# A change to a kernel

A Trainium2 kernel in raw Bass. Each change is traced through the code before it is run; then its result is given, and at the end why.

## The inputs

From the reference program:

~~~python
kernel_name = 'mk_adj_preln_d2_adj_64_4e852f'
_drawn_inputs = setup_inputs
def setup_inputs(seed: int = 0):
    np.random.seed(seed)
    _w = jnp.asarray
    def _rec_inputs():
        import jax
        import jax.numpy as jnp
        _gk = jax.random.key(seed)
        x = -0.000929 + 1 * jax.random.normal(jax.random.fold_in(_gk, 1), (8192, 64), jnp.float32)
        _a = jax.random.bernoulli(jax.random.fold_in(_gk, 2), 0.000488281, (8192, 8192))
        _a = jnp.logical_or(_a, jnp.swapaxes(_a, -1, -2))
        _a = jnp.logical_or(_a, jnp.eye(8192, dtype=bool))
        adj = _a.astype(jnp.int32)
        return x, adj
    x, adj = _rec_inputs()
    def _L0_gnn_setup():
        import jax, jax.numpy as jnp
        import numpy as np
        N = 16384
        D = 64
        key = jax.random.key(seed)
        kx, ka = jax.random.split(key)
        x = jax.random.normal(kx, (N, D), dtype=jnp.float32)
        adj = jax.random.randint(ka, (N, N), 0, 2, dtype=jnp.int32)
        return {'x': x, 'adj': adj}
    _L0_gnn_all = _L0_gnn_setup()
    _L0_gnn_in = {k: v for k, v in _L0_gnn_all.items() if k in ()}
    del _L0_gnn_all
    def _L1_gnn_setup():
        import jax, jax.numpy as jnp
        import numpy as np
        N = 12288
        IN_C = 64
        OUT_C = 64
        NEG_INF = -1000000000.0
        key = jax.random.key(seed)
        k1, k2, k3, k4 = jax.random.split(key, 4)
        x = jax.random.normal(k1, (N, IN_C), dtype=jnp.float32)
        edge_index = jax.random.randint(k2, (N, N), 0, 2, dtype=jnp.int32)
        weight_w = jax.random.normal(k3, (IN_C, OUT_C), dtype=jnp.float32) * (1.0 / np.sqrt(IN_C))
        weight_a = jax.random.normal(k4, (2 * OUT_C, 1), dtype=jnp.float32) * (1.0 / np.sqrt(OUT_C))
        bias = jnp.zeros((OUT_C,), dtype=jnp.float32)
        return {'x': x, 'edge_index': edge_index, 'weight_w': weight_w, 'weight_a': weight_a, 'bias': bias}
    _L1_gnn_all = _L1_gnn_setup()
    _L1_gnn_in = {k: v for k, v in _L1_gnn_all.items() if k in ('weight_w', 'weight_a', 'bias', )}
    del _L1_gnn_all
    return {
        "x": x,
        "adj": adj,
        "L1_gnn_weight_w": _L1_gnn_in["weight_w"],
        "L1_gnn_weight_a": _L1_gnn_in["weight_a"],
        "L1_gnn_bias": _L1_gnn_in["bias"],
    }
def setup_inputs(seed=0):
    import zlib
    import numpy as np
    out = dict(_drawn_inputs(seed))
    spreads = {'L1_gnn_bias': (0.0, 0.405)}
    factors = {'L1_gnn_weight_a': 2.908}
    for name, (base, spread) in spreads.items():
        noise = np.random.default_rng([zlib.crc32(name.encode()), seed]).standard_normal(out[name].shape)
        drawn = base * np.exp(spread * noise) if base else spread * noise
        out[name] = jnp.asarray(drawn.astype(out[name].dtype))
    for name, factor in factors.items():
        out[name] = (out[name] * factor).astype(out[name].dtype)
    return out
~~~

## The kernel

This version passes the check below. Parts that the changes do not touch are left out, as marked.

~~~python
import concourse.bass as bass
import concourse.mybir as mybir
from contextlib import ExitStack
F32 = mybir.dt.float32
BF16 = mybir.dt.bfloat16
FP8 = mybir.dt.float8e4
I32 = mybir.dt.int32
I8 = mybir.dt.int8
U8 = mybir.dt.uint8
U16 = mybir.dt.uint16
U32 = mybir.dt.uint32
ALU = mybir.AluOpType
# ... lines 13 to 23 left out
):
    N, D = x.shape
    P = 128
    T = N // P
    HALF = T // 2
    SUP = 4
    NS = T // SUP
    W4 = P // 8
    W1 = P // 16
    DE = D + 1
    SUPW = SUP * P
    CT = 16
    NCH = T // CT
    NE = 8
    T0 = CT // SUP + 1
# ... lines 39 to 41 left out
    KB = 1024
    HEAD = 4
    def done(k):
        return k + HEAD
    ctx = ExitStack()
    with ctx:
        def sb(name, shape, dt):
            return ctx.enter_context(nc.sbuf_tensor(name, shape, dt))
        def sem(name):
            return ctx.enter_context(nc.semaphore(name))
        words = sb("words", [P, NS, T, SUP, W1 // 2], U32)
        g_flat = sb("gparts", [P, T * 2 * 3 * DE], BF16)
        gparts = g_flat[:, :].rearrange("p (t g c d) -> p t g c d", t=T, g=2, c=3)
        arena = sb("arena", [P, 88 * KB], U8)
        ident = sb("ident", [P, P], F32)
        ones = sb("ones", [P, P], F32)
        pack4 = sb("pack4", [P, W4], BF16)
        s_col = sb("s_col", [P, T], F32)
        d_col = sb("d_col", [P, T], F32)
        w_cat = sb("w_cat", [D, D + 2], F32)
        wh_mean = sb("wh_mean", [P, D], F32)
        bias_b = sb("bias_b", [P, D], F32)
        flag = sb("flag", [P, 1], I32)
        d_abs = sb("d_abs", [P, 2], F32)
# ... lines 66 to 72 stand in the diff
                  (("act", nc.scalar), ("dve", nc.vector), ("pe", nc.tensor), ("pool", nc.gpsimd))}
        def region(lo, size, dt):
            return arena[:, lo:lo + size].bitcast(dt)
        QUART = N // 4
        adj_in = region(0, 32 * KB, I32).rearrange("p (s n) -> p s n", s=4)
        clamped_adj = region(32 * KB, 8 * KB, FP8).rearrange("p (s t i) -> p s t i", s=2, t=HALF)
# ... lines 79 to 85 stand in the diff
            return region(lo, SD, F32).rearrange("p (b d) -> p b d", b=SUP)
        base_sup, x1_sup = super_rows(79 * KB), super_rows(80 * KB)
        h1, square = super_rows(81 * KB), super_rows(82 * KB)
        h1_t = region(83 * KB, 2 * KB, F32)[0:D]
        wh = region(85 * KB, SUP * DE * 4, F32).rearrange("p (b d) -> p b d", b=SUP)
        wh_sum = super_rows(86 * KB + 64)
        small = region(87 * KB + 64, 8 * SUP * 4, F32).rearrange("p (k b) -> p k b", k=8)
        s_row = sb("s_row_sb", [1, SUPW], F32)
        g_full = sb("g_full", [P, 2, SUP, DE], F32)
        w_t = region(87 * KB + 256, D * 4, F32)[0:D]
        a_two = region(87 * KB + 512, 8, F32)[0:D]
        exps = region(87 * KB + 576, 2 * SUP * 4, F32).rearrange("p (g b) -> p g b", g=2)
        early = g_flat[:, :].bitcast(F32)
        HD = HALF * D
        x_all = early[:, 0:2 * HD].rearrange("p (k t d) -> p k t d", k=2, t=HALF)
        h_all = early[:, 2 * HD:4 * HD].rearrange("p (k t d) -> p k t d", k=2, t=HALF)
        sq_all = [early[:, 4 * HD:5 * HD].rearrange("p (t d) -> p t d", t=HALF),
                  words[:, NS - 2:NS, :, :, :].rearrange("p s t b w -> p (s t b w)").bitcast(F32).rearrange(
                      "p (t d) -> p t d", t=HALF)]
        st_all = early[:, 5 * HD:5 * HD + 8 * HALF].rearrange("p (h k t) -> p h k t", h=2, k=4)
        edges = region(0, 16 * KB, U8).rearrange("p (s t i) -> p s t i", s=2, t=CT)
        low = region(16 * KB, 16 * KB, U8).rearrange("p (s t i) -> p s t i", s=2, t=CT)
        sign = region(32 * KB, 8 * KB, I8).rearrange("p (s t i) -> p s t i", s=2, t=CT // 2)
        sums = region(52 * KB, SUP * 2 * DE * 4, F32).rearrange("p (b g d) -> p b g d", b=SUP, g=2)
        s_rows = region(40 * KB, 4 * KB, F32).rearrange("p (s i) -> p s i", s=2)
        x1_back = region(59 * KB, 2 * KB, F32).rearrange("p (s b d) -> p s b d", s=2, b=SUP)
        factors = region(61 * KB, 2 * T * 4, F32).rearrange("p (t g) -> p t g", g=2)
        partial_back = region(54 * KB + 256, SUP * 2 * DE * 4 * 2, F32).rearrange("p (s n) -> p s n", s=2)
        assert T0 + NE <= NS - 3 and NE % 2 == 0
        def unfilled(sup):
            return words[:, sup, :, :, :].rearrange("p t b w -> p (t b w)").bitcast(U8).rearrange(
                "p (t i) -> p t i", t=CT)
# ... lines 118 to 122 left out
        pair_sums = tail[:, 12 * DE:16 * DE].rearrange("p (n d) -> p n d", n=4)
# ... lines 124 to 128 left out
        s_rows_all = region(50 * KB, 32 * KB, F32)
        row_max = region(26 * KB, P * 4, F32)
        m_diag = region(27 * KB, P * 4, F32)
        m_cols = region(28 * KB, 4 * 4, F32)
        out1 = region(29 * KB, DE * 4, F32)
        tmp = region(30 * KB, T * 4, F32)
        x1_all = region(32 * KB, 16 * KB, F32).rearrange("p (t d) -> p t d", t=T)
# ... lines 136 to 142 left out
        def wait_apart(eng, s, value):
            eng.wait_ge(s, value)
            eng.sem_inc(waited[eng.engine], 1)
        class Chain:
            def __init__(self, eng, s, wait=None):
                self.eng, self.sem, self.n = eng, s, 0
                self.wait = wait or (lambda e, s, value: e.wait_ge(s, value))
            def link(self, ins):
                ins.then_inc(self.sem, 1)
                self.n = self.n + 1
                self.wait(self.eng, self.sem, self.n)
        def inverse_root(link, inv, var, t):
            link(nc.vector.reciprocal(inv, inv))
            link(nc.vector.tensor_tensor(t, inv, inv, ALU.mult))
            link(nc.vector.tensor_tensor(t, t, var, ALU.mult))
            link(nc.vector.tensor_scalar(t, t, -0.5, 1.5, ALU.mult, ALU.add))
            link(nc.vector.tensor_tensor(inv, inv, t, ALU.mult))
# ... lines 160 to 166 stand in the diff
        ln_mean, rest_ready = sem("ln_mean"), sem("rest_ready")
        h_ready = [sem("h_ready0"), sem("h_ready1")]
        w_in, wt_ready, wt_copied = sem("w_in"), sem("wt_ready"), sem("wt_copied")
        wa_ready, w_cat_ready = sem("wa_ready"), sem("w_cat_ready")
        centred, var_ready, dev_ready, h1_ready = sem("centred"), sem("var_ready"), sem("dev_ready"), sem("h1_ready")
        turned, h1_t_ready, projected = sem("turned"), sem("h1_t_ready"), sem("projected")
        s_copied, wh_copied, exp_ready, g_built = sem("s_copied"), sem("wh_copied"), sem("exp_ready"), sem("g_built")
        base_ready, base_stored = [sem("base_ready0"), sem("base_ready1")], sem("base_stored")
        base_in = [sem(f"base_in{b}") for b in range(SUP)]
        x1_stored, wh_stored, s_stored = sem("x1_stored"), sem("wh_stored"), sem("s_stored")
        d_abs_ready, d_all_ready, mean_sum_ready, mean_ready = (
            sem("d_abs_ready"), sem("d_all_ready"), sem("mean_sum_ready"), sem("mean_ready"))
        NB = SUP
        TURNS = T // NB
        def turns(eng, body, between=None):
            body(0)
            with eng.Fori(1, T0) as turn:
                body(turn)
            with eng.Fori(T0, T0 + NE) as turn:
                body(turn, [(turn - T0, j) for j in range(2)])
            if between:
                between()
            with eng.Fori(T0 + NE, TURNS - 1) as turn:
# ... lines 190 to 196 stand in the diff
            return isinstance(turn, int) and turn == TURNS - 1
        signs_ready, low_ready, masks_ready = sem("signs_ready"), sem("low_ready"), sem("masks_ready")
        chunk_done, first_copied, sums_ready = sem("chunk_done"), sem("first_copied"), sem("sums_ready")
        rows_out, out_done, l1_v = sem("rows_out"), sem("out_done"), sem("l1_v")
        edges_ready, biased = sem("edges_ready"), sem("biased")
        gen_v, gen_turned, gen_mdiag, gen_m = sem("gen_v"), sem("gen_turned"), sem("gen_mdiag"), sem("gen_m")
        gen_max, gen_z, gen_exp, gen_e, gen_sum = (
            sem("gen_max"), sem("gen_z"), sem("gen_exp"), sem("gen_e"), sem("gen_sum"))
        gen_rows = sem("gen_rows")
        s_in, x1_in = [sem("s_in0"), sem("s_in1")], [sem("x1_in0"), sem("x1_in1")]
        gen_in, factors_in, factors_ready = sem("gen_in"), sem("factors_in"), sem("factors_ready")
        pair_s_in, pair_signs, pair_edges_ready, pair_low_ready, pair_masks = (
            sem("pair_s_in"), sem("pair_signs"), sem("pair_edges"), sem("pair_low"), sem("pair_masks"))
        pair_done, pair_copied, pair_chain, pair_added, pair_stored = (
            sem("pair_done"), sem("pair_copied"), sem("pair_chain"), sem("pair_added"), sem("pair_stored"))
        partial_in, mean_taken = [sem("partial_in0"), sem("partial_in1")], sem("mean_taken")
        HC = CT // 2
        NH = 2 * NCH
        def order(s, par, c, lo):
            if lo:
                return s * (NCH - 1) + c - 1, (par * (NCH - 1) + c - 1) % 2
            return s * NCH + c - NE, (c + NE) % 2
        def load_s(sp, s, par):
            sp.dma_start(s_rows[:, par, :], s_sups[s].broadcast_to([P, SUPW])).then_inc(s_in[par], 16)
        def signs(act, s, par, h, lo):
# ... lines 222 to 224 left out
            wait_apart(act, low_ready, done(v * 2 + h % 2 + 1 - 2))
# ... lines 226 to 243 left out
        def split(dve, s, par, h, lo):
# ... lines 245 to 252 left out
            nc.vector.tensor_tensor(l16, e16, g16, ALU.bitwise_and).then_inc(low_ready, 1)
            dve.wait_ge(low_ready, done(u + 1))
            nc.vector.tensor_tensor(e16, e16, l16, ALU.bitwise_xor).then_inc(masks_ready, 1)
# ... lines 256 to 259 left out
        def multiply1(pe, s, par, h, lo):
            v, slot = order(s, par, h // 2, lo)
            wait_apart(pe, masks_ready, done(v * 2 + h % 2 + 1))
            for k in range(HC):
                tt = h * HC + k
                for b in range(SUP):
                    for g, m in ((0, edges), (1, low)):
                        last = nc.tensor.matmul(
                            psum[:, 4 * par + b, g * 3 * DE:(g + 1) * 3 * DE],
                            m[:, slot, (h % 2) * HC + k, b * P:(b + 1) * P].bitcast(FP8),
                            gparts[:, tt, g, :, :].rearrange("p c d -> p (c d)"),
                            start=(tt == lo * CT and g == 0), stop=(tt == T - 1), skip_group_check=True)
            if h % 2 == 1:
                last.then_inc(chunk_done, 1)
        with nc.Block() as block:
            @block.sync
            def _(sp):
                for k in range(2):
                    sp.dma_start(x_all[:, k], x_rows[:, k * HALF:(k + 1) * HALF, :]).then_inc(x_in[k], 16)
                def body(turn, pairs=()):
                    if pairs:
                        sup, j = pairs[0]
                        sp.wait_ge(s_stored, pairs[-1][0] * 16 + 32)
                        sp.wait_ge(pair_signs, done(sup * 2 + j))
                    for n, (sup, j) in enumerate(pairs):
                        sp.dma_start(pair_s[:, n, :], s_pairs[sup, j].broadcast_to([P, 2 * P])
                                     ).then_inc(pair_s_in, 16)
                    for m in range(4 * NB):
                        sp.wait_ge(clamped, done(turn * (4 * NB) + m + 1 - 4))
                        sp.dma_start(adj_in[:, m % 4, :],
                                     adj_rows[turn * NB + m // 4, :, (m % 4) * QUART:(m % 4 + 1) * QUART]
# ... lines 291 to 304 stand in the diff
                def norm_early(stage, k):
                    dst, square_k = h_all[:, k], sq_all[k]
                    mean, inv, var, t = (st_all[:, k, n, :] for n in range(4))
                    parts = h_parts[:, k * HALF:(k + 1) * HALF]
                    def over_d(v):
                        return v.unsqueeze(2).broadcast_to([P, HALF, D])
# ... lines 311 to 334 left out
                def clamp(turn, r):
                    n = turn * (2 * NB) + r
                    wait_apart(dve, packed, done(n + 1 - 2))
                    for q in range(2):
                        wait_apart(dve, adj_landed[2 * (r % 2) + q], (turn * NB + (r // 2 + 1)) * 16)
                        nc.vector.tensor_scalar(
                            clamped_adj[:, r % 2, q * HALF // 2:(q + 1) * HALF // 2, :].rearrange("p t i -> p (t i)"),
                            adj_in[:, 2 * (r % 2) + q, :],
                            0.0, 2.0, ALU.max, ALU.min, saturate=False).then_inc(clamped, 1)
                def unpack(turn, r):
# ... lines 345 to 371 stand in the diff
                def centre(sup):
                    dve.wait_ge(sum_added, done(sup * SUP + SUP))
                    dve.wait_ge(turned, done(sup))
                    dve.wait_ge(v_chain, chain.n)
                    link(nc.vector.tensor_reduce(out=mean, in_=x1_sup, axis=AXX, op=ALU.add))
                    link(nc.vector.tensor_scalar(mean, mean, 1.0 / D, None, ALU.mult))
                    nc.vector.tensor_tensor(h1, x1_sup, over_d(mean), ALU.subtract).then_inc(centred, 1)
                    dve.wait_ge(centred, done(sup + 1))
# ... lines 380 to 382 left out
                def scale(sup):
                    dve.wait_ge(v_chain, chain.n)
# ... lines 385 to 388 left out
                def take_wh(sup):
                    dve.wait_ge(projected, done(sup + 1))
                    dve.wait_ge(g_built, done(sup))
                    dve.wait_ge(wh_stored, sup * 16 + 16)
                    got = psum[:, 7, 0:SUP * (D + 2)].rearrange("p (k n) -> p k n", k=SUP)
# ... lines 394 to 396 left out
                    nc.vector.tensor_scalar(d4, got[:, :, D + 1], SAFE, None, ALU.min).then_inc(wh_copied, 1)
                nc.vector.memset(wh[:, :, D:DE], 1.0)
                for stage, k in ((0, 0), (0, 1), (1, 0)):
                    norm_early(stage, k)
                clamp(0, 0)
                for stage, k in ((2, 0), (1, 1)):
# ... lines 403 to 409 stand in the diff
                        chain.n = turn * LINKS + (count[0] - LINKS)
                    elif turn:
                        chain.n = count[0] + (TURNS - 2) * LINKS
                    for r in range(2 * NB):
                        if r < 2 * NB - 1:
                            if not (first(turn) and r == 0):
                                clamp(turn, r + 1)
# ... lines 417 to 422 stand in the diff
                            if r == 3:
                                take_turned_weights()
                            if r == 6:
                                take_w_a()
                        elif r == 1:
                            centre(turn - 1)
                        elif r == 2:
                            scale(turn - 1)
                        elif r == 5:
                            take_wh(turn - 1)
                        for n, (sup, j) in enumerate(pairs):
# ... lines 434 to 437 left out
                    if first(turn):
                        count[0] = chain.n
                e16 = pair_edges.rearrange("p t i -> p (t i)").bitcast(U16)
                l16 = pair_low.rearrange("p t i -> p (t i)").bitcast(U16)
                def spread_pair(sup, j):
                    dve.wait_ge(pair_done, done(sup * 2 + j))
                    e_view = e16.rearrange("p (t b m w) -> p t b m w", b=2, m=8, w=W1)
                    w_pair = words[:, sup, 0:CT, 2 * j:2 * j + 2, :].bitcast(U16)
                    spread(dve, [e_view[:, :, :, m, :] for m in range(8)], w_pair).then_inc(pair_edges_ready, 1)
                def split_pair(sup, j):
# ... lines 448 to 451 left out
                    nc.vector.tensor_tensor(l16, e16, g16, ALU.bitwise_and).then_inc(pair_low_ready, 1)
                    dve.wait_ge(pair_low_ready, done(u + 1))
                    nc.vector.tensor_tensor(e16, e16, l16, ALU.bitwise_xor).then_inc(pair_masks, 1)
                def between():
                    dve.wait_ge(pair_done, done(2 * NE))
                def take_turned_weights():
                    dve.wait_ge(wt_ready, 1)
                    nc.vector.tensor_copy(w_t, psum[0:D, 6, 0:D]).then_inc(wt_copied, 1)
                def take_w_a():
                    dve.wait_ge(wa_ready, 1)
                    nc.vector.tensor_copy(w_cat[:, D:D + 2], psum[0:D, 7, 0:2]).then_inc(w_cat_ready, 1)
# ... lines 463 to 471 left out
                dve.wait_ge(wh_copied, done(NS))
                link(nc.vector.tensor_reduce(out=d_abs[:, 0:1], in_=d_col[:, :], axis=AXX, op=ALU.max,
                                             apply_absolute_value=True))
                dve.sem_inc(d_abs_ready, 1)
# ... lines 476 to 478 left out
                dve.wait_ge(g_built, done(NS))
                link(nc.vector.tensor_reduce(out=square[:, 0, :], in_=wh_sum.rearrange("p b d -> p d b"),
                                             axis=AXX, op=ALU.add))
                dve.sem_inc(mean_sum_ready, 1)
# ... lines 483 to 486 left out
                nc.vector.tensor_scalar(wh_mean[:, :], psum[:, 6, 0:D], 1.0 / N, None, ALU.mult).then_inc(mean_taken, 1)
# ... lines 488 to 492 left out
            def _(pe):
                pe.wait_ge(consts_ready, 1)
                for s in (packed, multiplied, turned, projected, chunk_done, pair_done):
                    pe.sem_inc(s, HEAD)
                def pack(turn, r):
                    n = turn * (2 * NB) + r
                    pe.wait_ge(clamped, done(n * 2 + 2))
                    wait_apart(pe, evacuated, done(n + 1 - 2))
# ... lines 501 to 504 left out
                def multiply(turn, r):
                    n = turn * (2 * NB) + r
                    bank = 4 + (r // 2) % 2
                    if r % 2 == 0:
                        pe.wait_ge(sum_copied, done(turn * NB + r // 2 + 1 - 2))
                    wait_apart(pe, unpacked, done(n + 1))
                    m8 = mask0[:, r % 2, :, :].bitcast(FP8)
                    for t in range(HALF):
                        tt = (r % 2) * HALF + t
                        last = nc.tensor.matmul(psum[:, bank, 0:3 * D], m8[:, t, :],
                                                h_parts[:, tt, :, :].rearrange("p c d -> p (c d)"),
                                                start=(tt == 0), stop=(tt == T - 1))
                    last.then_inc(multiplied, 1)
                def turn_h(sup):
                    pe.wait_ge(s_copied, done(sup))
                    wait_apart(pe, h1_ready, sup + 1)
                    for k in range(SUP):
                        last = nc.tensor.transpose(psum[0:D, 6, k * P:(k + 1) * P], h1[:, k, :], ident[:, :])
                    last.then_inc(turned, 1)
                def project(sup):
                    pe.wait_ge(wh_copied, done(sup))
                    pe.wait_ge(w_cat_ready, 1)
                    wait_apart(pe, h1_t_ready, done(sup + 1))
                    nc.tensor.matmul(psum[0:1, 6, :], w_cat[:, D:D + 1], h1_t, start=True, stop=True)
                    for k in range(SUP):
                        last = nc.tensor.matmul(psum[:, 7, k * (D + 2):(k + 1) * (D + 2)],
                                                h1_t[:, k * P:(k + 1) * P], w_cat[:, :], start=True, stop=True)
                    last.then_inc(projected, 1)
                def turn_weights():
                    pe.wait_ge(w_in, 48)
                    pe.wait_ge(consts_ready, 2)
                    nc.tensor.transpose(psum[0:D, 6, 0:D], w_cat[:, 0:D], ident[0:D, 0:D]).then_inc(wt_ready, 1)
                def project_a():
                    pe.wait_ge(wt_copied, 1)
                    nc.tensor.matmul(psum[0:D, 7, 0:2], w_t, a_two, start=True, stop=True).then_inc(wa_ready, 1)
                def multiply_pair(sup, j, half):
# ... lines 541 to 546 stand in the diff
                            for g, m in ((0, pair_edges), (1, pair_low)):
                                last = nc.tensor.matmul(
                                    psum[:, 2 + b, g * 3 * DE:(g + 1) * 3 * DE],
                                    m[:, t, b * P:(b + 1) * P].bitcast(FP8),
                                    gparts[:, t, g, :, :].rearrange("p c d -> p (c d)"),
                                    start=(t == 0 and g == 0), stop=(t == CT - 1), skip_group_check=True)
                    if half == 1:
                        last.then_inc(pair_done, 1)
                def body(turn, pairs=()):
                    for r in range(2 * NB):
                        pair_products(pairs, r)
                        if r < 2 * NB - 1:
                            pack(turn, r + 1)
                        elif not last_turn(turn):
                            pack(turn + 1, 0)
                        if first(turn) and r < 2:
                            pe.wait_ge(h_ready[r], 1)
                        multiply(turn, r)
                        if first(turn):
# ... lines 566 to 573 left out
                def pair_products(pairs, r):
                    for n, (sup, j) in enumerate(pairs):
                        for half in range(2):
                            if r == MULTIPLY_AT[n][half]:
# ... lines 578 to 596 left out
            def _(act):
                for s in (evacuated, sum_copied, dev_ready, h1_t_ready, s_copied, exp_ready, signs_ready, first_copied,
                          pair_signs, pair_copied):
                    act.sem_inc(s, HEAD)
                act.sem_inc(s_stored, 16)
                act.sem_inc(wh_stored, 16)
                act.sem_inc(pair_stored, 16)
# ... lines 604 to 606 left out
                act.dma_start(bias_b[:, :], bias.rearrange("(a d) -> a d", a=1).broadcast_to([P, D])).then_inc(w_in, 16)
                def store_base():
                    for k in range(2):
                        act.wait_ge(base_ready[k], 1)
                        act.dma_start(base_dram[k * HALF:(k + 1) * HALF].rearrange("t q d -> q t d"), x_all[:, k]
                                      ).then_inc(base_stored, 16)
                def load_base(turn, b):
                    act.dma_start(base_sup[:, b, :], base_dram[turn * NB + b]).then_inc(base_in[b], 16)
                def norm_early(stage, k):
                    parts = h_parts[:, k * HALF:(k + 1) * HALF]
# ... lines 617 to 623 left out
                        nc.scalar.activation(st_all[:, k, 1, :], st_all[:, k, 2, :], ACT.Sqrt).then_inc(ln_a[k], 1)
                    elif stage == 2:
                        nc.scalar.activation(parts[:, :, 0, :], h_all[:, k], ACT.Copy).then_inc(ln_a[k], 1)
                    else:
                        nc.scalar.activation(parts[:, :, 1, :], sq_all[k], ACT.Copy).then_inc(ln_a[k], 1)
# ... lines 629 to 637 stand in the diff
                    act.wait_ge(sum_added, done(b + 1 - 2))
                    nc.scalar.activation(l0_sum[:, (r // 2) % 2, :, :].rearrange("p c d -> p (c d)"),
                                         psum[:, 4 + (r // 2) % 2, 0:3 * D], ACT.Copy, scale=0.5
                                         ).then_inc(sum_copied, 1)
                def store_x1(sup):
# ... lines 643 to 647 left out
                def copy_turned(sup):
                    act.wait_ge(turned, done(sup + 1))
                    act.wait_ge(projected, done(sup))
                    nc.scalar.activation(h1_t, psum[0:D, 6, :], ACT.Copy).then_inc(h1_t_ready, 1)
                def copy_s(sup):
                    act.wait_ge(projected, done(sup + 1))
                    act.wait_ge(s_stored, sup * 16 + 16)
                    nc.scalar.activation(s_row[:, :], psum[0:1, 6, :], ACT.Copy).then_inc(s_copied, 1)
                    act.wait_ge(s_copied, done(sup + 1))
                    act.dma_start(s_sups[sup], s_row[:, :]).then_inc(s_stored, 16)
                def take_exps(sup):
                    act.wait_ge(wh_copied, done(sup + 1))
                    act.wait_ge(g_built, done(sup))
                    nc.scalar.activation(exps[:, 0, :], small[:, 4, :], ACT.Exp)
                    nc.scalar.activation(exps[:, 1, :], small[:, 4, :], ACT.Exp, scale=SLOPE).then_inc(exp_ready, 1)
                    act.dma_start(wh_sups[sup], wh[:, :, 0:D]).then_inc(wh_stored, 16)
                def sign_pair(pairs, n, half):
                    sup, j = pairs[n]
                    if half == 0 and n == 0:
                        wait_apart(act, pair_s_in, (sup * 2 + j + len(pairs)) * 16)
                    if half == 0:
                        wait_apart(act, pair_low_ready, done(sup * 2 + j + 1 - 2))
                    for t in range(half * HC, (half + 1) * HC):
                        last = nc.scalar.activation(pair_sign[j][:, t, :], pair_s[:, n, :],
                                                    ACT.Sign, bias=d_col[:, t:t + 1])
                    if half == 1:
                        last.then_inc(pair_signs, 1)
                def copy_pair(sup, j):
                    u = sup * 2 + j
                    wait_apart(act, pair_done, done(u + 1))
                    wait_apart(act, pair_added, done(u))
                    nc.scalar.activation(pair_acc.rearrange("p (b g) c d -> p b (g c d)", b=2),
# ... lines 680 to 686 stand in the diff
                    for r in range(2 * NB):
                        if r < 2 * NB - 1:
                            evacuate(turn, r + 1)
                        elif not last_turn(turn):
                            evacuate(turn + 1, 0)
                        pair_copies(pairs, r)
                        if first(turn) and r == 0:
                            for stage, k in ((2, 1), (3, 1)):
                                norm_early(stage, k)
                        if last_turn(turn) and r == 6:
# ... lines 697 to 699 left out
                        if first(turn) and r == 1:
                            store_base()
                        if first(turn) and r == 5:
                            act.wait_ge(base_stored, 32)
                        if r in (1, 3) and not first(turn):
                            load_base(turn, r // 2 + 2)
                        if r in (5, 7) and not last_turn(turn):
                            load_base(turn + 1, r // 2 - 2)
                        if first(turn):
# ... lines 709 to 712 left out
                            root(sup)
                        elif r == 3:
                            copy_turned(sup)
                        elif r == 4:
                            copy_s(sup)
# ... lines 718 to 724 stand in the diff
                            copy_pair(sup, j)
                def pair_steps(pairs, r):
                    for n, (sup, j) in enumerate(pairs):
                        for half in range(2):
# ... lines 729 to 741 stand in the diff
                signs(act, 0, 0, 4, 1)
                copy_turned(NS - 1)
                signs(act, 0, 0, 5, 1)
                copy_s(NS - 1)
# ... lines 746 to 749 left out
                    signs(act, 1, 1, h, 1)
            @block.gpsimd
            def _(pool):
                chain = Chain(pool, p_chain, wait_apart)
                link = chain.link
                pool.sem_inc(sum_added, HEAD)
                pool.sem_inc(g_built, HEAD)
                pool.sem_inc(pair_added, HEAD)
                link(nc.gpsimd.memset(pack4[:, :], 0.0))
                for k in range(4):
                    for e in range(2):
                        link(nc.gpsimd.affine_select(
                            out=pack4[:, :], in_=pack4[:, :], compare_op=ALU.not_equal,
                            fill=float(4 ** (k + 4 * e)), base=-(32 * k + e), pattern=[[-2, W4]],
                            channel_multiplier=1))
                pool.sem_inc(consts_ready, 1)
# ... lines 766 to 770 left out
                pool.sem_inc(consts_ready, 1)
                pool.wait_ge(x_in[1], 16)
                pool.wait_ge(ln_mean, 1)
                nc.gpsimd.tensor_tensor(h_all[:, 1], x_all[:, 1], st_all[:, 1, 0, :].unsqueeze(2).broadcast_to(
                    [P, HALF, D]), ALU.subtract).then_inc(ln_v[1], 1)
                early_parts = h_parts[:, 0:HALF]
# ... lines 777 to 786 left out
                def add_sum(turn, r):
                    pool.wait_ge(sum_copied, done(turn * NB + r + 1))
# ... lines 789 to 791 left out
                    if first(turn):
                        base = x_all[:, 0, r, :]
                    else:
                        if r == 0:
                            pool.wait_ge(centred, done(turn))
# ... lines 797 to 800 left out
                def build(sup):
                    pool.wait_ge(exp_ready, done(sup + 1))
                    for g in range(2):
                        last = nc.gpsimd.tensor_tensor(g_full[:, g], wh, exps[:, g, :].unsqueeze(2).broadcast_to(
                            [P, SUP, DE]), ALU.mult)
                    link(last)
                    gp = gparts[:, bass.ds(sup * SUP, SUP), :, :, :].rearrange("p t g c d -> p g t c d")
                    for c in range(2):
                        for g in range(2):
                            last = nc.gpsimd.tensor_copy(gp[:, g, :, c, :], g_full[:, g])
                        link(last)
                        for g in range(2):
                            to = g_full[:, g] if c == 0 else gp[:, g, :, 2, :]
                            last = nc.gpsimd.tensor_tensor(to, g_full[:, g], gp[:, g, :, c, :], ALU.subtract)
                        link(last)
                    nc.gpsimd.tensor_tensor(wh_sum, wh_sum, wh[:, :, 0:D], ALU.add).then_inc(g_built, 1)
                def add_pair(sup, j):
                    u = sup * 2 + j
                    pool.wait_ge(pair_copied, done(u + 1))
# ... lines 820 to 826 stand in the diff
                    for n, (sup, j) in enumerate(pairs):
# ... lines 828 to 834 stand in the diff
                    if not isinstance(turn, int):
                        chain.n = turn * LINKS + (count[0] - LINKS)
                    elif turn:
                        chain.n = count[0] + (TURNS - 2) * LINKS
# ... lines 839 to 846 stand in the diff
                build(NS - 1)
                pool.wait_ge(d_abs_ready, 1)
                nc.gpsimd.partition_all_reduce(d_abs[:, 1:2], d_abs[:, 0:1], P, RMAX).then_inc(d_all_ready, 1)
        fin = sb("fin", [P, SUP, 3], F32)
        PAIRS1, PAIRS0 = (NE - 2) // 2, (NE + 1) // 2
        def lo_of(s):
            return int(s < NE)
        def superblocks(eng, body):
            with eng.Fori(0, PAIRS1) as pair:
                for par in range(2):
                    body(pair * 2 + par, par, 1, 1, 1)
            for s in range(2 * PAIRS1, 2 * PAIRS0):
                body(s, s % 2, lo_of(s), lo_of(s + 1), lo_of(s + 2))
            with eng.Fori(PAIRS0, NS // 2 - 1) as pair:
                for par in range(2):
                    body(pair * 2 + par, par, 0, 0, 0)
            body(NS - 2, 0, 0, 0, None)
        with nc.Block() as block:
            @block.sync
            def _(sp):
                general = sp.value_load(flag[0:1, 0:1], min_val=0, max_val=1)
                with sp.If(general == 0):
# ... lines 869 to 875 stand in the diff
                            sp.wait_ge(signs_ready, done(v * 2 + 2))
                            load_s(sp, s + 2, par)
                        sp.wait_ge(rows_out, done(s + 1))
                        sp.dma_start(out_rows[s], x1_back[:, par]).then_inc(out_done, 16)
                        if partial:
                            load_partial(s + 2, par)
                        if more:
                            sp.wait_ge(out_done, s * 16 + 16)
# ... lines 884 to 887 left out
                    with sp.Fori(0, PAIRS1) as pair:
# ... lines 889 to 892 left out
                    with sp.Fori(PAIRS0, NS // 2 - 1) as pair:
# ... lines 894 to 897 left out
                with sp.Else():
                    sp.dma_start(s_rows_all, s_dram.broadcast_to([P, N])).then_inc(gen_in, 16)
                    for k in range(NS):
                        sp.dma_start(wh_all[:, k * SUP:(k + 1) * SUP, 0:D], wh_sups[k]).then_inc(gen_in, 16)
                    sp.dma_start(x1_all.rearrange("p (s b) d -> p s (b d)", b=SUP), x1_dram.rearrange("s q n -> q s n")
                                 ).then_inc(gen_in, 16)
                    with sp.Fori(0, NS) as s:
                        sp.wait_ge(gen_rows, done(s * SUP + SUP))
                        sp.dma_start(out_rows[s], x1_all[:, bass.ds(s * SUP, SUP), :]).then_inc(out_done, 16)
                sp.wait_ge(out_done, 16 * NS)
            @block.scalar
            def _(act):
                general = act.value_load(flag[0:1, 0:1], min_val=0, max_val=1)
                with act.If(general == 0):
# ... lines 912 to 919 left out
                    def body(s, par, lo, lo1, lo2):
# ... lines 921 to 935 left out
            def _(dve):
                general = dve.value_load(flag[0:1, 0:1], min_val=0, max_val=1)
                with dve.If(general == 0):
                    dve.sem_inc(rows_out, HEAD)
                    dve.sem_inc(sums_ready, HEAD)
# ... lines 941 to 944 left out
                    def finish(s, par, lo):
                        count = [0]
                        def link(ins):
                            count[0] += 1
                            ins.then_inc(l1_v, 1)
                            dve.wait_ge(l1_v, (s * (STEPS + 1) if lo else s * STEPS + NE) + count[0])
# ... lines 951 to 957 left out
                        dve.sem_inc(sums_ready, 1)
                        if lo:
                            dve.wait_ge(partial_in[par], (s - par) * 8 + 16)
# ... lines 961 to 983 left out
                        dve.sem_inc(rows_out, 1)
                        assert count[0] == STEPS + lo
                    def body(s, par, lo, lo1, lo2):
# ... lines 987 to 994 left out
                with dve.Else():
                    dve.sem_inc(gen_rows, HEAD)
# ... lines 997 to 1003 left out
                    with dve.Fori(0, NS) as s:
                        for k in range(SUP):
                            b = s * SUP + k
                            count = [0]
                            def link(ins):
                                count[0] += 1
                                ins.then_inc(gen_v, 1)
                                wait_apart(dve, gen_v, b * STEPS + count[0] + 1)
# ... lines 1012 to 1021 left out
                            dve.sem_inc(gen_max, 1)
# ... lines 1023 to 1030 left out
                            dve.sem_inc(gen_mdiag, 1)
# ... lines 1032 to 1040 left out
                            dve.sem_inc(gen_z, 1)
                            wait_apart(dve, gen_exp, b + 1)
                            link(nc.vector.tensor_tensor(z_all, z_all, e8, ALU.mult))
                            dve.sem_inc(gen_e, 1)
# ... lines 1045 to 1056 left out
            def _(pe):
                general = pe.value_load(flag[0:1, 0:1], min_val=0, max_val=1)
                with pe.If(general == 0):
                    def body(s, par, lo, lo1, lo2):
# ... lines 1061 to 1067 left out
                with pe.Else():
                    with pe.Fori(0, T) as b:
                        pe.wait_ge(gen_max, b + 1)
                        nc.tensor.transpose(psum[:, 0, 0:P], row_max, ident[:, :]).then_inc(gen_turned, 1)
                        pe.wait_ge(gen_mdiag, b + 1)
                        nc.tensor.matmul(psum[:, 1, 0:P], ones[:, :], m_diag, start=True, stop=True).then_inc(gen_m, 1)
# ... lines 1074 to 1099 left out
        args.append(nc.dram_tensor(name, a.shape, mybir.dt.from_np(a.dtype), kind="ExternalInput").ap())
# ... lines 1101 to 1104 left out
~~~

## The check

Each version is built for the chip and then run in the instruction-level simulator with its race detector on. The run must end, and the outputs must be finite and agree with the reference within bounds. A version can fail by a data race, a semaphore race, a deadlock, NaN or inf, wrong values, a read of memory that it has not written, or a refusal by the build. The simulator fills memory that was never written with NaN and refuses most reads of bytes that still belong to an earlier tile.

## Change 1, to the kernel above

~~~diff
--- before.py
+++ after.py
@@ -66,7 +66,7 @@
         psum = ctx.enter_context(nc.psum_tensor("psum", [P, 8, 512], F32))
         x1_dram = nc.dram_tensor("x1_rows", [NS, P, SUP * D], F32, kind="Internal").ap()
         wh_dram = nc.dram_tensor("wh_rows", [NS, P, SUP * D], F32, kind="Internal").ap()
-        partial_dram = nc.dram_tensor("partial_sums", [NE, P, SUP * 2 * DE], F32, kind="Internal").ap()
+        partial_dram = nc.dram_tensor("partial_sums", [NE + 1, P, SUP * 2 * DE], F32, kind="Internal").ap()
         base_dram = nc.dram_tensor("base_rows", [T, P, D], F32, kind="Internal").ap()
         s_dram = nc.dram_tensor("s_row", [1, N], F32, kind="Internal").ap()
         waited = {e.engine: sem(f"waited_{n}") for n, e in
@@ -79,7 +79,7 @@
         words4 = region(40 * KB, 4 * KB, U16).rearrange("p (s t w) -> p s t w", s=4, t=HALF)
         mask0 = region(44 * KB, 8 * KB, U8).rearrange("p (s t i) -> p s t i", s=2, t=HALF)
         h_parts = region(52 * KB, 24 * KB, BF16).rearrange("p (t c d) -> p t c d", t=T, c=3)
-        any4 = region(76 * KB, HALF * W4 * 2, U32).rearrange("p (t w) -> p t w", t=HALF)
+        TWOS = 0xAAAA
         l0_sum = region(77 * KB, 6 * D * 4, F32).rearrange("p (s c d) -> p s c d", s=2, c=3)
         SD = SUP * D * 4
         def super_rows(lo):
@@ -160,7 +160,7 @@
         x_in = [sem("x_in0"), sem("x_in1")]
         adj_landed = [sem(f"adj_landed{k}") for k in range(4)]
         clamped, packed, evacuated = sem("clamped"), sem("packed"), sem("evacuated")
-        unpacked, multiplied = sem("unpacked"), sem("multiplied")
+        unpacked, multiplied, kept = sem("unpacked"), sem("multiplied"), sem("kept")
         sum_copied, sum_added = sem("sum_copied"), sem("sum_added")
         consts_ready, v_chain, p_chain = sem("consts_ready"), sem("v_chain"), sem("p_chain")
         ln_v, ln_a = [sem("ln_v0"), sem("ln_v1")], [sem("ln_a0"), sem("ln_a1")]
@@ -190,7 +190,7 @@
                 body(turn)
             body(TURNS - 1)
         SIGN_AT, SPREAD_AT, SPLIT_AT = ((0, 1), (2, 3)), (0, 4), (2, 5)
-        MULTIPLY_AT, COPY_AT, STORE_AT, ADD_AT = ((3, 4), (6, 7)), (4, 7), (6, 8), (2, 3)
+        MULTIPLY_AT, COPY_AT, STORE_AT, ADD_AT = ((3, 4), (6, 7)), (4, 7), (7, 1), (2, 3)
         def first(turn):
             return isinstance(turn, int) and turn == 0
         def last_turn(turn):
@@ -291,14 +291,14 @@
                                      ).then_inc(adj_landed[m % 4], 16)
                 turns(sp, body)
                 for s in range(2):
-                    sp.wait_ge(unpacked, done(2 * T - 2 + 2 * s))
+                    sp.wait_ge(kept, done(T - 1 + s))
                     load_s(sp, s, s)
                 sp.wait_ge(x1_stored, 16 * NS)
                 sp.wait_ge(wh_stored, 16 * NS + 16)
                 sp.wait_ge(s_stored, 16 * NS + 16)
             @block.vector
             def _(dve):
-                for s in (clamped, unpacked, centred, wh_copied, low_ready, masks_ready, pair_low_ready):
+                for s in (clamped, unpacked, kept, centred, wh_copied, low_ready, masks_ready, pair_low_ready):
                     dve.sem_inc(s, HEAD)
                 chain = Chain(dve, v_chain)
                 link = chain.link
@@ -345,27 +345,21 @@
                     n = turn * (2 * NB) + r
                     dve.wait_ge(evacuated, done(n + 1))
                     dve.wait_ge(multiplied, done(n + 1 - 2))
-                    dve.wait_ge(v_chain, chain.n)
-                    w32 = words4[:, r % 4, :, :].rearrange("p t w -> p (t w)").bitcast(U32)
                     m16 = mask0[:, r % 2, :, :].rearrange("p t i -> p (t i)").bitcast(U16).rearrange(
                         "p (t k w) -> p t k w", t=HALF, k=4)
-                    nc.vector.scalar_tensor_tensor(
-                        out=any4.rearrange("p t w -> p (t w)"), in0=w32, scalar=1, in1=w32,
-                        op0=ALU.logical_shift_right, op1=ALU.bitwise_or).then_inc(v_chain, 1)
                     for k in range(4):
                         last = nc.vector.tensor_scalar(
                             m16[:, :, k, :], words4[:, r % 4, :, :], 6 - 2 * k, 0x4040,
                             ALU.logical_shift_left, ALU.bitwise_and)
                     last.then_inc(unpacked, 1)
-                    chain.n = chain.n + 1
-                    dve.wait_ge(v_chain, chain.n)
-                    link(nc.vector.tensor_scalar(any4, any4, 0x55555555, None, ALU.bitwise_and))
-                    hs = slice((r % 2) * HALF, (r % 2 + 1) * HALF)
+                def keep(turn, b):
+                    dve.wait_ge(unpacked, done(turn * (2 * NB) + 2 * b + 2))
+                    both = words4[:, 2 * b % 4:2 * b % 4 + 2, :, :].rearrange("p s t w -> p (s t w)")
+                    link(nc.vector.tensor_scalar(both, both, TWOS, TWOS, ALU.bitwise_and, ALU.bitwise_xor))
+                    w32 = both.bitcast(U32).rearrange("p (t w) -> p t w", t=T)
                     nc.vector.scalar_tensor_tensor(
-                        out=words[:, turn, hs, r // 2, :],
-                        in0=any4[:, :, W1 // 2:W1], scalar=1, in1=any4[:, :, 0:W1 // 2],
-                        op0=ALU.logical_shift_left, op1=ALU.bitwise_or).then_inc(v_chain, 1)
-                    chain.n = chain.n + 1
+                        out=words[:, turn, :, b, :], in0=w32[:, :, 0:W1 // 2], scalar=1, in1=w32[:, :, W1 // 2:W1],
+                        op0=ALU.logical_shift_right, op1=ALU.bitwise_or).then_inc(kept, 1)
                 mean, inv, var, t4, d4 = (small[:, n, :] for n in range(5))
                 def over_d(v):
                     return v.unsqueeze(2).broadcast_to([P, SUP, D])
@@ -403,7 +397,7 @@
                     norm_early(stage, k)
                 clamp(0, 1)
                 norm_early(2, 1)
-                LINKS = 3 * 2 * NB + 4 + 5
+                LINKS = NB + 4 + 5
                 count = [0]
                 def body(turn, pairs=()):
                     if not isinstance(turn, int):
@@ -417,6 +411,8 @@
                         elif not last_turn(turn):
                             clamp(turn + 1, 0)
                         unpack(turn, r)
+                        if r % 2 == 1:
+                            keep(turn, r // 2)
                         if first(turn):
                             if r < 2:
                                 norm_early((3, 4)[r], 1)
@@ -541,6 +537,7 @@
                     u = sup * 2 + j
                     if half == 0:
                         pe.wait_ge(pair_copied, done(u))
+                        pe.wait_ge(g_built, done(CT // SUP))
                         wait_apart(pe, pair_masks, u + 1)
                     for t in range(half * HC, (half + 1) * HC):
                         for b in range(2):
@@ -629,9 +626,10 @@
                 def evacuate(turn, r):
                     n = turn * (2 * NB) + r
                     act.wait_ge(packed, done(n + 1))
-                    act.wait_ge(unpacked, done(n + 1 - 4))
+                    act.wait_ge(kept, done(turn * NB + r // 2 + 1 - 2))
                     nc.scalar.activation(words4[:, r % 4, :, :].rearrange("p t w -> p (t w)"),
-                                         psum[:, r % 2, :], ACT.Copy).then_inc(evacuated, 1)
+                                         psum[:, r % 2, :], ACT.Copy, scale=-1.0, bias=float(TWOS)
+                                         ).then_inc(evacuated, 1)
                 def copy_sum(turn, r):
                     b = turn * NB + r // 2
                     act.wait_ge(multiplied, done(turn * (2 * NB) + r + 1))
@@ -680,7 +678,7 @@
                                          psum[:, 2:4, 0:6 * DE], ACT.Copy).then_inc(pair_copied, 1)
                 def store_pair(sup, j):
                     act.wait_ge(pair_added, done(sup * 2 + j + 1))
-                    act.dma_start(partial_dram[sup][:, j * 4 * DE:(j + 1) * 4 * DE],
+                    act.dma_start(partial_dram[sup + 1][:, j * 4 * DE:(j + 1) * 4 * DE],
                                   pair_sums.rearrange("p n d -> p (n d)")).then_inc(pair_stored, 16)
                 def body(turn, pairs=()):
                     sup = turn - 1
@@ -718,7 +716,6 @@
                         elif r == 5:
                             take_exps(sup)
                         pair_steps(pairs, r)
-                    pair_steps(pairs, 2 * NB)
                 def pair_copies(pairs, r):
                     for n, (sup, j) in enumerate(pairs):
                         if r == COPY_AT[n]:
@@ -729,13 +726,15 @@
                             if r == SIGN_AT[n][half]:
                                 sign_pair(pairs, n, half)
                         if r == STORE_AT[n]:
-                            store_pair(sup, j)
+                            store_pair(sup - j, j)
                 for stage, k in ((0, 0), (1, 0), (0, 1)):
                     norm_early(stage, k)
                 evacuate(0, 0)
                 for stage, k in ((2, 0), (1, 1), (3, 0)):
                     norm_early(stage, k)
-                turns(act, body)
+                def between():
+                    store_pair(NE - 1, 1)
+                turns(act, body, between)
                 store_x1(NS - 1)
                 signs(act, 0, 0, 3, 1)
                 root(NS - 1)
@@ -820,7 +819,7 @@
                     nc.gpsimd.tensor_tensor(pair_acc[:, :, 1, :], pair_acc[:, :, 1, :], pair_acc[:, :, 2, :], ALU.add
                                             ).then_inc(pair_chain, 1)
                     wait_apart(pool, pair_chain, u + 1)
-                    wait_apart(pool, pair_stored, u * 16 + 16)
+                    wait_apart(pool, pair_stored, u * 16 + 32)
                     nc.gpsimd.tensor_tensor(pair_sums, pair_acc[:, :, 0, :], pair_acc[:, :, 1, :], ALU.add
                                             ).then_inc(pair_added, 1)
                 def add_pairs(pairs, r):
@@ -828,7 +827,7 @@
                         if r == ADD_AT[n]:
                             add_pair(sup, j)
                 def between():
-                    pool.wait_ge(pair_stored, 2 * NE * 16 + 16)
+                    pool.wait_ge(pair_stored, 2 * NE * 16 + 32)
                 LINKS = 2 * NB + 5
                 count = [0]
                 def body(turn, pairs=()):
@@ -839,8 +838,8 @@
                     for r in range(NB):
                         add_sum(turn, r)
                         add_pairs(pairs, r)
-                        if r == (3 if last_turn(turn) else 2) and not first(turn):
-                            build(turn - 1)
+                    if not first(turn):
+                        build(turn - 1)
                     if first(turn):
                         count[0] = chain.n
                 turns(pool, body, between)
@@ -869,7 +868,7 @@
                     def load_x1(s, par):
                         sp.dma_start(x1_back[:, par], x1_sups[s]).then_inc(x1_in[par], 16)
                     def load_partial(s, par):
-                        sp.dma_start(partial_back[:, par], partial_dram[s]).then_inc(partial_in[par], 16)
+                        sp.dma_start(partial_back[:, par], partial_dram[s + 1]).then_inc(partial_in[par], 16)
                     def rows(s, par, lo, more=True, partial=False):
                         if more:
                             v, _ = order(s, par, NCH - 1, lo)
~~~

### Trace

1. Hunks in order.
- `partial_dram` grows to `NE + 1` = 9 slabs.
- `any4` (76 KB) goes; `TWOS = 0xAAAA` appears.
- New semaphore `kept`.
- `STORE_AT` goes from (6, 8) to (7, 1).
- The SP tail waits on `kept` before `load_s` fills `s_rows`.
- `kept` gets HEAD on DVE.
- `unpack` loses its three chained operations. New `keep(turn, b)` works on `words4` pairs and writes `words`.
- `LINKS` becomes `NB + 4 + 5`; `keep` is called at odd r.
- The PE pair multiply waits `g_built`.
- `evacuate` waits `kept` and computes TWOS minus the sum.
- `store_pair` uses slab `sup + 1`. The final `pair_steps(pairs, 2 * NB)` goes, the store index is `sup - j`, and ACT gets a `between`.
- Pool's `pair_stored` thresholds rise by 16, and `build` moves after all four r.
- `load_partial` reads slab `s + 1`.

2. Bits. Clamped values are 0, 1 or 2, packed as base-4 digits, so the largest sum is 2·21845 = 43690 = 0xAAAA. `scale=-1.0, bias=float(TWOS)` gives digit 2−d with no borrow, exact in fp32 and in range for U16. The low bit of 2−d is set only for d = 1, the same as for d, so `0x4040` still yields the same `mask0`. In `keep`, `& 0xAAAA` leaves the high bit only for d = 0, and the XOR turns it into d ≠ 0. The old path stored `(w | w>>1) & 0x5555` with the low word half at even bits and the high half shifted to odd bits. The new one shifts words 0:4 right by one and ORs words 4:8 at odd bits. The layout is identical.

3. Shapes. Each `words4` slot is 32·16 U16 = 1 KiB. Two slots hold 1024 U16 = 512 U32 = 64·8, matching `t=T` with w = 8. The output `words[:, turn, :, b, :]` is [128, 64, 4] and so are both inputs. `2 * b % 4` is 0, 2, 0, 2 for b = 0..3, matching slots r%4 of r = 2b and 2b+1. Both ALU operations of each new instruction are bit operations, on U16 and U32 in SBUF. The activation evaluates scale·in+bias, reading PSUM and writing SBUF, as ScalarE may.

4. Is `words4` overwritten too early? `evacuate(0,0)` waits `kept >= done(-1)` = 3, and HEAD gives 4. `evacuate(0,4)`, into slot 0, waits done(0·4+2+1−2) = done(1) = 5, which is `keep(0,0)`. `evacuate(15,7)` waits done(62), so pairs through 61 are kept; pair 61 was the previous user of slots 2 and 3. `keep` itself waits `unpacked` through 2b+2, so the mask reads precede its in-place write. `link` waits for that write before the OR reads it. Closed by `kept` being attached to the OR.

5. Could that wait lock? ACT at r=3 issues `evacuate(turn, 4)`, needing `keep(turn, 0)`, which DVE runs at r=1 from evacuations 0 and 1. At r=7 ACT issues `evacuate(turn+1, 0)`, needing `keep(turn, 2)` at DVE r=5. Both are already supplied.

6. `s_rows` overlays `words4`: par 0 on slots 0,1 and par 1 on slots 2,3. s=0 waits done(63), so pair 62 (last turn, b=2, slots 0,1) is finished. s=1 waits done(64), the last pair. Exact.

7. `v_chain` count. `unpack` adds none now and `keep` adds one by its link, four per turn; the other nine are untouched, giving 13. Turn 1 starts at `count[0]`; turn 15 at `count[0] + 14·LINKS`, after 14 middle turns. Exact.

8. `words` used to be completed under `v_chain`; `spread_pair` on DVE now reads without an own wait on `kept`. For sup 0 at turn 5, is the write complete? ACT waited on `kept` in later evacuations, and DVE's `unpack` waits `evacuated`. That chain passes pair 3 well before turn 5. The final pairs are covered by SP's wait done(64) before block 1 ends.

9. Build moved. Pool's turn t ends with build(t−1). ACT `take_exps(t-1)` and DVE `take_wh(t-1)` wait `g_built >= done(t-1)`, meaning build(t−2), from the end of pool turn t−1. Does add_sum(t,3) need anything held up by build(t−1)? It needs ACT's copy at r=7, which waits on no such build. No cycle. Pair products at turn 5 read `gparts` rows 0..15, supers 0..3; build(3) is at the end of pool turn 4, and the new wait done(4) = 8 covers it. Link order changes, but the pool total 2·NB+5 does not.

10. Pair stores. At turn 5, n=1 at r=1 gives `store_pair(-1, 1)`: it waits `pair_added >= done(0)` = 4 and passes, then stores to `partial_dram[0]`, which no load reads. `pair_stored` becomes 16+16 = 32. add(u=0) waits 32; add(u=1) waits 48, reached by the (0,0) store at r=7; add(u=15) waits 272 = 32 + 15·16. ACT's `between` stores (7,1), reaching 288, which is pool's `2 * NE * 16 + 32`. Exact, and every add waits for all stores issued before it.

11. Lock check: at r=7 ACT first runs `copy_pair(sup,1)`, needing add(sup,0), which pool reaches after add_sum 2 (ACT copy for b=2 at r=5). Then store (sup,0) waits on that same add. add(sup,1) needs this store, the copy and sum 3. The next turn's r=1 store waits add(sup,1), whose inputs were issued before. In `between`, add(7,1) comes before pool's build(11) and its own `between`, so it is reachable.

12. The dummy store reads `pair_sums` before any add. Were those bytes ever written? `pair_sums` is `tail[:, 12 * DE:16 * DE]`, and `tail` is defined in left-out lines. The buffers around it are recycled storage, and early norm data (`sq_all`, `st_all`) covers parts of such storage. Nothing printed fixes the offset, so neither an initialised nor an unwritten read follows. Nobody consumes the value either way. This stays open.

13. Slab indices: stores hit 1..8 for j=0 in sup 0..7, and 0..7 plus the `between` store at 8 for j=1. `load_partial(s)` reads s+1, at most 8, inside nine slabs. Each slab 1..8 gets both halves.

14. Recycled memory at the end of the pair turns. Pool waits 288 before its turn 13, so build(12) cannot overwrite a pending store. If `tail` lies in late `words` supers: `evacuate(14,0)` follows ACT's copy of b=54, which waits `sum_added >= done(53)`, a pool sum of turn 13, issued after 288 was seen. DVE's turn 14 writes follow that.

15. Weighing. The bit algebra, slot reuse, chain count and store counts close with exact numbers. The riskiest access is the dummy store of `pair_sums` at turn 5: its order against add(0) closes by `wait_apart(pool, pair_stored, u * 16 + 32)`, while its initialisation rests on an unprinted offset. No failure follows from the printed lines, so the forecast is a pass, with an unwritten read as the remaining risk.

Verdict before the run: it passes the check (chance of passing: 75 in 100).

### Result

The version read memory that it had not written, or went out of bounds.

~~~text
RuntimeError: Attempt to read data for sbuf tensor gparts (id: 7) accessed memory that's uninitialized
~~~

## Trying a fix

Step 12 left this open. The `gparts` bytes called uninitialized are likely `pair_sums`, read by the placeholder `store_pair(-1, 1)` that `store_pair(sup - j, j)` creates at turn 5, before any `add_pair`. A repair can write those bytes first; a DVE memset in turn 0 keeps the deferred stores.

~~~diff
--- before.py
+++ after.py
@@ -421,4 +421,6 @@
                             if r == 6:
                                 take_w_a()
+                            if r == 7:
+                                link(nc.vector.memset(pair_sums, 0.0))
                         elif r == 1:
                             centre(turn - 1)
~~~

The memset completes under `v_chain` in turn 0, and later `kept` increments that ACT waits on order it before the placeholder store. The extra link is absorbed by `count[0]`, so `LINKS` stays 13. At r = 7 the early norm readers should be finished. The risks are the unprinted offset of `tail`, an unprinted use of those bytes, and a second fault behind the first; a pass remains likely. Chance of passing: 84 in 100.

The patched version passed the check.

The run confirms that writing `pair_sums` before the placeholder store removes the message, and that the extra link upsets no count; the patched version was not run on a chip. The patch cures the unwritten read and keeps the deferred stores. It adds one DVE memset with its wait in turn 0. That the early readers of those bytes are finished at r = 7 rests partly on left-out lines.

## Why change 1 failed

The deciding rule, no read of unwritten memory, comes from the check. Before the change, `store_pair(0, 0)` waited for done(1) = 5 on `pair_added`, which only an add supplies, so `pair_sums` was written before every store. On a chip the stale bytes would go only to the second half of `partial_dram[0]`, which no load reads. By the code only the checker objects.

The trace in hindsight. Step 12 asked the right question, "Were those bytes ever written?", and left it open with "Nothing printed fixes the offset"; step 15 then weighed it into a pass. Step 10 had already found that the wait "passes" at 4, without drawing the consequence: HEAD is a bare increment and stands for no write.

Steps 10 and 12 together show that `pair_sums` has no printed writer before the store, since add(0) waits for that store. Only an alias could have filled the bytes. Step 12 named early norm data, but did not size it. The printed views of `early` end at 5·2048 + 256 = 10496 floats, 41984 bytes, while `g_flat` holds 64·2·3·65·2 = 49920 bytes per partition. The last 7936 bytes get no early data through those views, and the builds waited for by turn 5 cover only rows 0 to 15. That `pair_sums` lies in `gparts`, and where, rests on the left-out definition of `tail`; the name in the message and the patched run, which writes only `pair_sums`, bear it out. Relying on a chance alias was the weaker assumption. "Nobody consumes the value" answers the chip question, not the check. The other counts recomputed here, 288, the slabs and the `LINKS` total of 13, hold, and the patched version passed with them unchanged.

To carry over. When a software-pipelined store is shifted so that its first trip is a dummy, check whether its wait is met by the head-start increment alone, and find who writes the source buffer before that trip. An unused result does not excuse the read under a checker that tracks uninitialised memory.
